# A change to a kernel

A Trainium2 kernel in raw Bass for eight cores. Each change is traced through the code before it is run; then its result is given, and at the end why.

## The inputs

The reference program's inputs, by name, type and shape, before any split over the cores:

~~~text
x: float32 [4, 512, 512]
ctx_1024: float32 [4, 512, 256]
g_xattn: float32 [2]
g_ffn: float32 [2]
L0_xattn_Wq: float32 [128, 256]
L0_xattn_bq: float32 [128]
L0_xattn_Wk: float32 [128, 256]
L0_xattn_bk: float32 [128]
L0_ffn_w_gate_up: float32 [4096, 512]
L0_ffn_w_down: float32 [512, 2048]
L1_xattn_Wq: float32 [512, 2048]
L1_xattn_Wk: float32 [256, 2048]
L1_xattn_Wv: float32 [256, 2048]
L1_xattn_Wo: float32 [2048, 512]
L1_xattn_gq: float32 [128]
L1_xattn_gk: float32 [128]
L1_ffn_gate_w: float32 [512, 8]
L1_ffn_w1: float32 [8, 512, 256]
L1_ffn_b1: float32 [8, 256]
L1_ffn_w2: float32 [8, 256, 512]
L1_ffn_b2: float32 [8, 512]
L1_ffn_shared_w1: float32 [512, 512]
L1_ffn_shared_b1: float32 [512]
L1_ffn_shared_w2: float32 [512, 512]
L1_ffn_shared_b2: float32 [512]
~~~

## The kernel

This version passes the check below. Parts that the changes do not touch are left out, as marked.

~~~python
from contextlib import ExitStack
import numpy as np
from concourse import mybir
F32 = mybir.dt.float32
F32R = mybir.dt.float32r
ALU = mybir.AluOpType
ACT = mybir.ActivationFunctionType
AX_X = mybir.AxisListType.X
CORES = 8
P = 128
B, S, D = 4, 512, 512
N = B * S // CORES
HALVES = S // N
T = N // P
SC = S // P
DC = D // P
CC = 256 // P
INTER = 2048
GCOLS = 256
IC = GCOLS // P
SWIGLU_GROUPS = INTER // GCOLS
H, HD = 16, 128
PAIRS = H // 2
QUADS = H // 4
E = 8
EXPERT_GROUPS = E + 2
EPS = 1e-5
B2_ROWS = 64 + E + 1
TILE = 1024
COL_BQ, COL_BK, COL_GQ, COL_GK, COL_B1 = 4, 5, 6, 7, 8
NCOL = COL_B1 + EXPERT_GROUPS * IC
RAW_SLOTS, RING = 3, 4
WARM_UP, KEEP_WARM = 9, (7, 1)
SWIGLU_FILL = {
# ... lines 35 to 43 left out
SWIGLU_ORDER = []
# ... lines 45 to 47 left out
EVAC_ORDER = []
# ... lines 49 to 62 left out
HEAD_FILL = [("V", 0, t) for t in range(4)] + [("V", 1, t) for t in range(4)] + [("K", 0, 0), ("K", 0, 1)]
HEAD_BANKS = [0, 1, 2, 3, 0, 1, 2, 3, 0, 1]
GAP_FILL = [("V", 2, t) for t in range(4)] + [("V", 3, t) for t in range(4)]
KV_TASKS = [x for x in HEAD_FILL + SWIGLU_ORDER + GAP_FILL if x[0] in ("K", "KT", "V")]
GAP_BANKS = [2, 3, 6, 7] + [2, 3, 6, 7, 3, 6, 0, 1]
KV_BANK = HEAD_BANKS + [2 + n % 2 for n in range(len(KV_TASKS) - len(HEAD_BANKS) - len(GAP_BANKS))] + GAP_BANKS
OUT_FIRST = {h: [(h - 1, t) for t in range(T)] for h in range(1, H)}
for _h, _late in ((9, []), (10, []), (11, []), (12, []), (13, [(8, 1), (9, 1)]), (14, [(10, 1)]), (15, [(11, 1)])):
    OUT_FIRST[_h] = [(_h - 1, 0)] + _late
OUT_EARLY, OUT_LAST = [(13, 1)], [(12, 1), (15, 0), (14, 1), (15, 1)]
OUT_ORDER = [x for h in range(1, H - 1) for x in OUT_FIRST[h]] + OUT_EARLY + OUT_FIRST[H - 1] + OUT_LAST
QUERY_LEAD = 3
FIRST_RELEASES = {h: [("Wq", h // 2 + 1)] for h in range(1, 12, 2)}
SECOND_RELEASES = {h: [("Wo", h // 2 - 1)] for h in range(3, 10, 2)}
FIRST_RELEASES[14] = [("Wo", 4), ("Wq", 7)]
SECOND_RELEASES[15] = [("Wo", 5)]
ATTENTION_TILES = [("Wq", 1)] + [x for p in range(2, PAIRS) for x in (("Wq", p), ("Wo", p - 2))] + [
    ("Wo", PAIRS - 2), ("Wo", PAIRS - 1)]
EXPERT_TILES = [("w1", 0)] + [x for g in range(1, EXPERT_GROUPS) for x in (("w1", g), ("w2", g - 1))] + [
    ("w2", EXPERT_GROUPS - 1)]
LAST_PARTS = [(t, slice(0, D)) for t in range(T - 1)] + [(T - 1, slice(n * D // 2, (n + 1) * D // 2)) for n in range(2)]
SWIGLU_TILES = [(x[0], x[1]) for x in SWIGLU_ORDER if x[0] in "gud" or (x[0] in ("K", "V") and x[2] == 3)]
TILES = [("V", 0), ("V", 1), ("K", 0)] + [x for x in SWIGLU_TILES if x != ("K", 0)] + [("V", 2), ("Wq", 0), ("V", 3)] + ATTENTION_TILES + EXPERT_TILES
TILE_AT = {tile: i for i, tile in enumerate(TILES)}
LO_ON_VECTOR = [tile[0] in ("g", "d", "w2") and tile != ("g", 0) or tile in (("V", 1), ("K", 1), ("K", 2), ("V", 2), ("u", 1)) for tile in TILES]
def lo_count(i):
    return LO_ON_VECTOR[:i + 1].count(LO_ON_VECTOR[i])
def wo_count(h, t):
    return OUT_ORDER.index((h, t)) + 1
def kv_at(task):
    return KV_TASKS.index(task)
def kv_done(n):
    return KV_BANK[:n + 1].count(KV_BANK[n])
def kv_count(kind, task):
    return [x[0] for x in KV_TASKS[:kv_at(task) + 1]].count(kind)
def three(nc, out, a_hi, a_lo, b_hi, b_lo, first, last):
    nc.tensor.matmul(out, a_hi, b_hi, start=first, stop=False)
    nc.tensor.matmul(out, a_hi, b_lo, start=False, stop=False)
    return nc.tensor.matmul(out, a_lo, b_hi, start=False, stop=last)
def expert_parts(g):
    return LAST_PARTS if g == EXPERT_GROUPS - 1 else [(t, slice(0, D)) for t in range(T)]
def f32(ap):
    return ap.bitcast(F32)
def build(nc, x_in, ctx_in, wa_in, wkv_in, wb_in, wc_in, wd_in, cols_in, gate_in, b2_in, out):
    ctx = ExitStack()
    with ctx:
        def sb(name, shape, dt=F32):
            return ctx.enter_context(nc.sbuf_tensor(name, shape, dt))
        def sem(name):
            return ctx.enter_context(nc.semaphore(name))
        X = sb("X", [P, T, D])
        XN = sb("XN", [P, T, D])
        P32 = XN
        RAW = sb("RAW", [P, RAW_SLOTS, TILE])
        SQ = sb("SQ", [P, 4 * (HD + 1)])
        SQ_K = SQ[:, :].rearrange("p (h d) -> p h d", h=4)
        IDENT = sb("IDENT", [P, P])
        COLS = sb("COLS", [P, NCOL])
        GATE_RAW = sb("GATE_RAW", [P, DC, E])
        B2_RAW = sb("B2_RAW", [B2_ROWS, D])
        TRI = sb("TRI", [P, E, E])
        TG = sb("TG", [P, 4])
        GQK = sb("GQK", [P, 1])
        ONE = sb("ONE", [P, 2])
        WARM = sb("WARM", [P, 2])
        ST = sb("ST", [P, T, 6])
        MV = sb("MV", [P, T, 2])
        VE = sb("VE", [P, T])
        RSTD = sb("RSTD", [P, T])
        SHIFT = sb("SHIFT", [P, T])
        NHALF = sb("NHALF", [P, 4 * SC])
        NMAX = sb("NMAX", [P, SC])
        SUMS = sb("SUMS", [P, SC])
        RSUM = sb("RSUM", [P, SC])
        NB = sb("NB", [P, T])
        SSK = sb("SSK", [P, SC, 4])
        RK = sb("RK", [P, SC, 4])
        VQ = sb("VQ", [P, 2 * T])
        SQ_Q = sb("SQ_Q", [P, 2, HD + 1])
        RQ = sb("RQ", [P, 2, 2, T])
        XTh = sb("XTh", [P, DC, N], F32R)
        XTl = sb("XTl", [P, DC, N], F32R)
        W_hi = sb("W_hi", [P, RING, TILE], F32R)
        W_lo = sb("W_lo", [P, RING, TILE], F32R)
        CP = sb("CTX_OR_PROBS", [P, 2, TILE], F32R)
        QH = sb("HIDDEN_OR_QUERIES", [P, 2, 512], F32R)
        KT = sb("KT", [P, H * 2 * S], F32R)
        V012 = sb("V012", [P, 3, 2, SC, 512], F32R)
        with nc.sbuf_tensor("WORK", [P, 4096], F32) as WORK:
            pass
        V3 = sb("V3", [P, 2, SC, 512], F32R)
        PS = ctx.enter_context(nc.psum_tensor("PS", [P, 8, 512], F32))
# ... lines 155 to 157 left out
        def keys(h):
            return KT[:, 2 * S * h:2 * S * h + S], KT[:, 2 * S * h + S:2 * S * (h + 1)]
        def values(q):
            v = V012[:, q] if q < 3 else V3
            return v[:, 0], v[:, 1]
# ... lines 163 to 171 left out
        kv_mm = sem("kv_mm")
        kv_free = {bank: sem(f"kv_free{bank}") for bank in (0, 1, 2, 3, 6, 7)}
# ... lines 174 to 179 left out
        q_mm, q_cp, q_pow, q_sq, qt_mm, q_hi, q_lo, vq, rq, s_mm, c_max, c_nb, c_exp, c_rsum, c_nrm, c_t_mm, c_t_hi, c_t_lo = (
            sem("c_" + n) for n in ("q_mm", "q_cp", "q_pow", "q_sq", "qt_mm", "q_hi", "q_lo", "vq", "rq", "s_mm", "max", "nb", "exp", "rsum", "nrm",
                                    "t_mm", "t_hi", "t_lo"))
        pv_mm, o_hi, o_lo, wo_mm, c_acc = (sem("c_" + n) for n in ("pv_mm", "o_hi", "o_lo", "wo_mm", "acc"))
        gate_ld, b2_zero, gate_hi, gate_lo, b2_hi, b2_lo, tri = (
            sem("d_" + n) for n in ("gate_ld", "b2_zero", "gate_hi", "gate_lo", "b2_hi", "b2_lo", "tri"))
        lgt_mm, lgt, lg_mm, lg, gate_exp, gate_step, gates, gt_mm, gt_hi, gt_lo = (
            sem("d_" + n) for n in ("lgt_mm", "lgt", "lg_mm", "lg", "gate_exp", "gate_step", "gates", "gt_mm", "gt_hi", "gt_lo"))
        e1_mm, e32, e_hi, e_lo, e2_mm, d_acc, stored = (
            sem("d_" + n) for n in ("e1_mm", "e32", "e_hi", "e_lo", "e2_mm", "acc", "stored"))
        def tile_source(tile):
            kind, k = tile
            if kind in ("K", "V"):
                return wkv_in[k, "KV".index(kind)]
            if kind in ("g", "u", "d"):
                return wb_in[k, "gud".index(kind)]
            if kind in ("Wq", "Wo"):
                return wc_in[k, ("Wq", "Wo").index(kind)]
            return wd_in[k, ("w1", "w2").index(kind)]
        def tile_done(tile):
            kind, k = tile
            return {"K": (kv_mm, 0), "V": (kv_mm, 0), "g": (g_mm, k + 1), "u": (u_mm, k + 1), "d": (d_mm, T * (k + 1)),
                    "Wq": (q_mm, 2 * k + 2), "Wo": (wo_mm, max(wo_count(2 * k + j, t) for j in range(2) for t in range(T)) if kind == "Wo" else 0), "w1": (e1_mm, IC * (k + 1)),
                    "w2": (e2_mm, T * (k + 1))}[kind] if kind not in ("K", "V") else (kv_mm, kv_at((kind, k, 3)) + 1)
        def raw_of(i):
            slot = (i + 2) % RAW_SLOTS
            return slot, (i + 2) // RAW_SLOTS + (slot > 0)
        def parts(tile):
            slot = TILE_AT[tile] % RING
            return W_hi[:, slot, :], W_lo[:, slot, :]
        def wait_tile(pe, tile):
            i = TILE_AT[tile]
            pe.wait_ge(w_lo[LO_ON_VECTOR[i]], lo_count(i))
        def tile_hi(act, i):
            slot, loads = raw_of(i)
            act.wait_ge(raw_ld[slot], 16 * loads)
            if i >= RING:
                act.wait_ge(*tile_done(TILES[i - RING]))
            nc.scalar.activation(W_hi[:, i % RING, :], RAW[:, slot, :], ACT.Copy).then_inc(w_hi, 1)
        def tile_lo(eng, ops, i):
            eng.wait_ge(w_hi, i + 1)
            ops.tensor_tensor(W_lo[:, i % RING, :], RAW[:, raw_of(i)[0], :], f32(W_hi[:, i % RING, :]),
                              ALU.subtract).then_inc(w_lo[LO_ON_VECTOR[i]], 1)
        def lo_after(eng, ops, tile):
            i = TILE_AT[tile] + RING
            if i < len(TILES) and LO_ON_VECTOR[i] == (ops is nc.vector):
                tile_lo(eng, ops, i)
        def tile_after(act, tile):
            i = TILE_AT[tile] + RING
            if i < len(TILES):
                tile_hi(act, i)
        MIX_BANK = 4
        LN_BANKS = [[2, 3], [6, 7], [4, 5], [4, 5]]
        HALF_BANKS = [5, 6]
        def ln_stats(dve, k, t):
            nc.vector.bn_stats(ST[:, t, :], X[:, t, :]).then_inc(ln_stat, 1)
            dve.wait_ge(ln_stat, T * k + t + 1)
            nc.vector.bn_aggr(MV[:, t, :], ST[:, t, :]).then_inc(ln_mv, 1)
        def ln_rsqrt(pool, k, t):
            pool.wait_ge(ln_mv, T * k + t + 1)
            nc.gpsimd.tensor_scalar(VE[:, t:t + 1], MV[:, t, 1:2], EPS, None, ALU.add).then_inc(ln_ve, 1)
            pool.wait_ge(ln_ve, T * k + t + 1)
            nc.gpsimd.tensor_tensor(RSTD[:, t:t + 1], VE[:, t:t + 1], NHALF[:, 0:1], ALU.pow).then_inc(ln_rstd, 1)
        def ln_minus_mean(pool, k, t):
            pool.wait_ge(ln_rstd, T * k + t + 1)
            nc.gpsimd.tensor_scalar(SHIFT[:, t:t + 1], MV[:, t, 0:1], RSTD[:, t:t + 1], -1.0, ALU.mult,
                                    ALU.mult).then_inc(ln_shift, 1)
        def ln_scale_scalar(act, t, shifts):
            act.wait_ge(ln_shift, shifts)
            nc.scalar.activation(XN[:, t, :], X[:, t, :], ACT.Identity, bias=SHIFT[:, t:t + 1],
                                 scale=RSTD[:, t:t + 1]).then_inc(ln_xn, 1)
        def ln_scale(dve, k, t):
            dve.wait_ge(ln_rstd, T * k + t + 1)
            nc.vector.tensor_scalar(XN[:, t, :], X[:, t, :], MV[:, t, 0:1], RSTD[:, t:t + 1], ALU.subtract,
                                    ALU.mult).then_inc(ln_xn, 1)
        def ln_transpose(pe, k, t):
            pe.wait_ge(ln_xn, T * k + t + 1)
            for c in range(DC):
                last = nc.tensor.transpose(PS[:, LN_BANKS[k][t], c * P:(c + 1) * P], XN[:, t, c * P:(c + 1) * P], IDENT[:, :])
            last.then_inc(ln_tr, 1)
        def ln_tile(k, t):
            rows = slice(t * P, (t + 1) * P)
            return PS[:, LN_BANKS[k][t], :].rearrange("p (c n) -> p c n", c=DC), XTh[:, :, rows], XTl[:, :, rows]
        def ln_hi_part(act, k, t):
            bank, hi, _ = ln_tile(k, t)
            act.wait_ge(ln_tr, T * k + t + 1)
            nc.scalar.activation(hi, bank, ACT.Copy).then_inc(ln_hi, 1)
        def ln_lo_part(dve, k, t):
            bank, hi, lo = ln_tile(k, t)
            dve.wait_ge(ln_hi, T * k + t + 1)
            nc.vector.tensor_tensor(lo, bank, f32(hi), ALU.subtract).then_inc(ln_lo, 1)
        def kv_products(pe, task, which):
# ... lines 272 to 274 left out
            for k in which:
# ... lines 276 to 278 left out
                    pe.wait_ge(w_hi, TILE_AT[(kind, q)] + 1)
                x, w = ((CTh, wh), (CTl, wh), (CTh, wl))[k]
                for c in range(CC):
                    last = nc.tensor.matmul(PS[:, KV_BANK[kv_at(task)], :], x[:, c, rows], w[:, c * 512:(c + 1) * 512],
                                            start=c == 0 and k == 0, stop=c == CC - 1 and k == 2)
            return last
        def ln_scale_half(dve, n):
            part = slice(n * 2 * P, (n + 1) * 2 * P)
            dve.wait_ge(ln_rstd, T * 4)
            nc.vector.tensor_scalar(XN[:, 1, part], X[:, 1, part], MV[:, 1, 0:1], RSTD[:, 1:2], ALU.subtract,
                                    ALU.mult).then_inc(ln_xn, 1)
        def ln_transpose_half(pe, n):
            pe.wait_ge(ln_xn, T * 3 + 2 + n)
            for c in (2 * n, 2 * n + 1):
                last = nc.tensor.transpose(PS[:, HALF_BANKS[n], c * P:(c + 1) * P], XN[:, 1, c * P:(c + 1) * P], IDENT[:, :])
            last.then_inc(ln_tr, 1)
        def ln_half(n):
            cs, rows = slice(2 * n, 2 * n + 2), slice(P, 2 * P)
            bank = PS[:, HALF_BANKS[n], :].rearrange("p (c n) -> p c n", c=DC)
            return bank[:, cs], XTh[:, cs, rows], XTl[:, cs, rows]
        def ln_hi_half(act, n):
            bank, hi, _ = ln_half(n)
            act.wait_ge(ln_tr, T * 3 + 2 + n)
            nc.scalar.activation(hi, bank, ACT.Copy).then_inc(ln_hi, 1)
        def ln_lo_half(dve, n):
            bank, hi, lo = ln_half(n)
            dve.wait_ge(ln_hi, T * 3 + 2 + n)
            nc.vector.tensor_tensor(lo, bank, f32(hi), ALU.subtract).then_inc(ln_lo, 1)
        def kv_tensor(pe, task):
            kind, q, t = task
            n = kv_at(task)
            bank = KV_BANK[n]
            if task in (("V", 0, 2), ("V", 0, 3)):
                pe.wait_ge(a_qk_lo, 3)
            if task in (("V", 1, 2), ("V", 1, 3)):
                pe.wait_ge(ln_lo, t - 1)
            if kv_done(n) > 1:
                pe.wait_ge(kv_free[bank], kv_done(n) - 1)
            if kind == "KT":
                for c in range(SC):
                    pe.wait_ge(k_norm, SC * q + c + 1)
                    last = nc.tensor.transpose(PS[:, bank, c * P:(c + 1) * P], K32[:, c, t * HD:(t + 1) * HD], IDENT[:, :])
            else:
                kv_products(pe, task, (0, 1))
                last = kv_products(pe, task, (2,))
            last.then_inc(kv_mm, 1)
        def kv_scalar(act, task):
            kind, q, t = task
            n = kv_at(task)
            act.wait_ge(kv_mm, n + 1)
            bank = PS[:, KV_BANK[n], :]
            if kind == "K":
                nc.scalar.activation(K32[:, t, :], bank, ACT.Copy).then_inc(kv_free[KV_BANK[n]], 1)
            elif kind == "KT":
                nc.scalar.activation(keys(4 * q + t)[0], bank, ACT.Copy, scale=GQK[:, 0:1]).then_inc(kt_hi, 1)
            else:
                nc.scalar.activation(values(q)[0][:, t, :], bank, ACT.Copy).then_inc(v_hi, 1)
        def k_square(act, q, t):
            at = kv_at(("K", q, t))
            act.wait_ge(kv_free[KV_BANK[at]], kv_done(at))
            if q or t:
                act.wait_ge(k_sum, SC * q + t)
            nc.scalar.activation(SQ_K[:, :, 0:HD], K32[:, t, :].rearrange("p (h d) -> p h d", h=4), ACT.Square).then_inc(k_pow, 1)
        def kv_vector(dve, task):
            kind, q, t = task
            n = kv_at(task)
            bank = PS[:, KV_BANK[n], :]
            if kind == "K":
                dve.wait_ge(k_pow, SC * q + t + 1)
                if q:
                    dve.wait_ge(k_rms, SC * (q - 1) + t + 1)
                if q == 0 and t == 0:
                    dve.wait_ge(k_eps, 1)
                nc.vector.tensor_reduce(SSK[:, t, :], SQ_K[:, :, :], AX_X, ALU.add).then_inc(k_sum, 1)
            elif kind == "KT":
                kh, kl = keys(4 * q + t)
                dve.wait_ge(kt_hi, kv_count("KT", task))
                nc.vector.scalar_tensor_tensor(kl, bank, GQK[:, 0:1], f32(kh), ALU.mult, ALU.subtract).then_inc(
                    kv_free[KV_BANK[n]], 1)
            else:
                vh, vl = values(q)
                dve.wait_ge(v_hi, kv_count("V", task))
                nc.vector.tensor_tensor(vl[:, t, :], bank, f32(vh[:, t, :]), ALU.subtract).then_inc(kv_free[KV_BANK[n]], 1)
        def k_scale(pool, q, t):
            n = SC * q + t + 1
            pool.wait_ge(k_sum, n)
            nc.gpsimd.tensor_tensor(RK[:, t, :], SSK[:, t, :], NHALF[:, 0:4], ALU.pow).then_inc(k_rms, 1)
            pool.wait_ge(k_rms, n)
            k = K32[:, t, :].rearrange("p (h d) -> p h d", h=4)
            nc.gpsimd.tensor_tensor(k, k, RK[:, t, :].unsqueeze(2).to_broadcast([P, 4, HD]), ALU.mult).then_inc(k_norm, 1)
        AP32 = WORK[:, 0:2048].rearrange("p (t n) -> p t n", t=SC)
        APTh = KT[:, 8192:10240].rearrange("p (c m) -> p c m", c=SC)
# ... lines 371 to 375 left out
        SIL = WORK[:, 0:512]
        Hh, Hl = (QH[:, k, :].rearrange("p (i n) -> p i n", i=IC) for k in range(2))
        Qh, Ql = (QH[:, k, :].rearrange("p (h n) -> p h n", h=2) for k in range(2))
        def head_parts(h):
            at = 2 * S * h
            return KT[:, at:at + N], KT[:, at + N:at + 2 * N]
        EH = [[KT[:, 2048 * s + 512 * k:2048 * s + 512 * (k + 1)].rearrange("p (i n) -> p i n", i=IC) for k in range(2)]
# ... lines 383 to 386 left out
        def expert_bank(g, n):
            return E2_BANK[g % 2] + n if n < T else E2_BANK[1 - g % 2]
        BIAS = [COLS[:, COL_BQ:COL_BQ + 1], COLS[:, COL_BK:COL_BK + 1]]
        QK_PARTS = [(0, slice(0, S), 2), (1, slice(0, S // 2), 3), (1, slice(S // 2, S), 0)]
        GATE_BANK, UP_BANK = [6, 4], [7, 5]
        Q_BANK, O_BANK, S_BANK, T_BANK = 2, 3, 4, 6
        LG_BANK, GT_BANK, E1_BANK, E2_BANK = 0, 1, [2, 3], [4, 6]
        E32 = [PS[:, bank, :] for bank in E1_BANK]
        Q32 = SQ
        LOG = SQ[:, 0:16].rearrange("p (t e) -> p t e", t=T)
        RANK = SQ[:, 16:32].rearrange("p (t e) -> p t e", t=T)
        GATES = SQ[:, 192:384].rearrange("p (t k e) -> p t k e", t=T, k=3)
        GS = SQ[:, 50:66].rearrange("p (t e) -> p t e", t=T)
        LGT = SQ[0:E, 128:128 + N]
        LMAX, GSUM = SQ[:, 66:68], SQ[:, 68:70]
        CMP, CEQ = (SQ[:, 192 + 128 * k:320 + 128 * k].rearrange("p (t e j) -> p t e j", t=T, e=E) for k in range(2))
        def load_context(eng, c):
            eng.dma_start(RAW[:, 0, c * S:(c + 1) * S], ctx_in[:, c * S:(c + 1) * S]).then_inc(ctx_ld[c], 16)
        with nc.Block() as block:
            @block.sync
            def _(sp):
# ... lines 408 to 412 left out
                for i, tile in enumerate(TILES):
                    if i == 1:
                        sp.dma_start(X[:, 0, :], x_in[0:P, :]).then_inc(x_ld[0], 16)
                        sp.wait_ge(ctx_lo, CC)
                    if i == 2:
                        sp.dma_start(X[:, 1, :], x_in[P:2 * P, :]).then_inc(x_ld[1], 16)
                        sp.wait_ge(wa_lo, 1)
                    if i >= RAW_SLOTS:
                        sp.wait_ge(w_lo[LO_ON_VECTOR[i - RAW_SLOTS]], lo_count(i - RAW_SLOTS))
                    sp.dma_start(RAW[:, raw_of(i)[0], :], tile_source(tile)).then_inc(raw_ld[raw_of(i)[0]], 16)
                    if tile == ("Wq", 0):
                        sp.dma_start(GATE_RAW[:, :, :], gate_in).then_inc(gate_ld, 16)
                        sp.wait_ge(b2_zero, 1)
                        for k in range(3):
                            sp.dma_start(B2_RAW[32 * k:32 * k + E + 1, :], b2_in).then_inc(gate_ld, 16)
                for n, (t, part) in enumerate(LAST_PARTS):
                    sp.wait_ge(d_acc, T * (EXPERT_GROUPS - 1) + n + 1)
# ... lines 430 to 432 left out
            def _(pool):
                nc.gpsimd.memset(IDENT[:, :], 0.0).then_inc(setup, 1)
                pool.wait_ge(setup, 1)
                nc.gpsimd.affine_select(out=IDENT[:, :], in_=IDENT[:, :], compare_op=ALU.not_equal, fill=1.0,
                                        base=0, pattern=[[-1, P]], channel_multiplier=1).then_inc(setup, 1)
                nc.gpsimd.memset(ONE[:, :], 1.0).then_inc(setup, 1)
                nc.gpsimd.memset(NHALF[:, :], -0.5).then_inc(setup, 1)
                pool.wait_ge(setup, 4)
                nc.gpsimd.memset(SQ_K[:, :, HD:HD + 1], HD * EPS).then_inc(k_eps, 1)
                nc.gpsimd.memset(SQ_Q[:, :, HD:HD + 1], HD * EPS).then_inc(vq, 1)
                nc.gpsimd.memset(B2_RAW[:, :], 0.0).then_inc(b2_zero, 1)
                nc.gpsimd.memset(TRI[:, :, :], 1.0).then_inc(tri, 1)
                pool.wait_ge(tri, 1)
                nc.gpsimd.affine_select(out=TRI[:, :, :], in_=TRI[:, :, :], compare_op=ALU.is_gt, fill=0.0, base=0,
                                        pattern=[[1, E], [-1, E]], channel_multiplier=0).then_inc(tri, 1)
                def tile_after(tile):
                    lo_after(pool, nc.gpsimd, tile)
                def query_rms(p):
                    pool.wait_ge(q_sq, T * (p + 1))
                    if p >= 2:
                        pool.wait_ge(c_exp, T * 2 * (p - 1))
                    nc.gpsimd.tensor_tensor(RQ[:, p % 2].rearrange("p h t -> p (h t)"), VQ[:, :], NHALF[:, 0:2 * T],
                                            ALU.pow).then_inc(rq, 1)
# ... lines 456 to 469 left out
                for kind, *which in EVAC_ORDER:
                    if kind == "K":
                        k_scale(pool, *which)
                    elif kind == "split":
                        if which[0] == ("d", SWIGLU_GROUPS - 2):
                            for t in range(T):
                                ln_rsqrt(pool, 2, t)
                            pool.wait_ge(ln_xn, T * 3)
                        tile_after(which[0])
                tile_after(("V", 2))
                query_rms(0)
                tile_after(("Wq", 0))
                tile_after(("V", 3))
                for h in range(H):
                    if h % 2 and h + 1 < H:
                        query_rms((h + 1) // 2)
# ... lines 486 to 490 left out
                tile_after(("Wo", PAIRS - 2))
                tile_after(("Wo", PAIRS - 1))
# ... lines 493 to 495 left out
            def _(act):
                load_context(act, 0)
                for c in range(CC):
                    act.wait_ge(ctx_ld[c], 16)
                    nc.scalar.activation(CTh[:, c, :], RAW[:, 0, c * S:(c + 1) * S], ACT.Copy).then_inc(ctx_hi, 1)
                act.wait_ge(cols_ld, 16)
                nc.scalar.activation(TG[:, :], COLS[:, 0:4], ACT.Tanh).then_inc(tanh_done, 1)
# ... lines 503 to 506 left out
                def attention_exp(t):
                    act.wait_ge(a_max, t + 1)
                    nc.scalar.activation(AP32[:, t, :], PS[:, 4 + t, :], ACT.Exp, bias=NMAX[:, t:t + 1],
                                         accum_out=SUMS[:, t:t + 1]).then_inc(a_exp, 1)
                def attention_hi(c):
                    act.wait_ge(a_t_mm, c + 1)
                    nc.scalar.activation(APTh[:, c, :], PS[:, 4 + c, :], ACT.Copy).then_inc(a_t_hi, 1)
                attention_exp(0)
                attention_exp(1)
# ... lines 516 to 545 left out
                def hidden_hi(g):
                    act.wait_ge(h32, g + 1)
                    if g:
                        act.wait_ge(d_mm, T * g)
                    nc.scalar.activation(QH[:, 0, :], PS[:, UP_BANK[g % 2], :], ACT.Copy).then_inc(h_hi, 1)
                for block_ in EVAC_ORDER:
                    kind, g = block_[:2]
# ... lines 553 to 569 left out
                def copy_queries(p, t):
                    act.wait_ge(q_mm, T * p + t + 1)
                    if p:
                        act.wait_ge(qt_mm, p)
                    pair = slice(t * 2 * HD, (t + 1) * 2 * HD)
                    nc.scalar.activation(Q32[:, pair], PS[:, Q_BANK, pair], ACT.Copy).then_inc(q_cp, 1)
                def square_queries(p, t):
                    act.wait_ge(q_cp, T * p + t + 1)
                    if p or t:
                        act.wait_ge(q_sq, T * p + t)
                    pair = slice(t * 2 * HD, (t + 1) * 2 * HD)
                    nc.scalar.activation(SQ_Q[:, :, 0:HD], Q32[:, pair].rearrange("p (j d) -> p j d", j=2), ACT.Square).then_inc(q_pow, 1)
                def split_queries(p):
                    act.wait_ge(qt_mm, p + 1)
                    if p:
                        act.wait_ge(s_mm, T * 2 * p)
                    nc.scalar.activation(QH[:, 0, :], PS[:, Q_BANK, :], ACT.Copy).then_inc(q_hi, 1)
                def exps(h, t):
                    act.wait_ge(c_nb, T * h + t + 1)
                    nc.scalar.activation(PS[:, S_BANK + t, :], PS[:, S_BANK + t, :], ACT.Exp, bias=NB[:, t:t + 1],
                                         scale=RQ[:, h // 2 % 2, h % 2, t:t + 1],
                                         accum_out=SUMS[:, t:t + 1]).then_inc(c_exp, 1)
                def head_hi(h):
                    act.wait_ge(pv_mm, h + 1)
                    nc.scalar.activation(head_parts(h)[0], PS[:, O_BANK, 0:N], ACT.Copy).then_inc(o_hi, 1)
                for task in GAP_FILL[:3]:
                    kv_scalar(act, task)
# ... lines 597 to 607 left out
                kv_scalar(act, GAP_FILL[6])
                exps(0, 0)
                exps(0, 1)
                kv_scalar(act, GAP_FILL[7])
                copy_queries(1, 0)
                square_queries(1, 0)
                for h in range(H):
                    if h:
                        head_hi(h - 1)
                    for j in range(2):
                        act.wait_ge(c_t_mm, 2 * h + j + 1)
                        if h and j == 0:
                            act.wait_ge(pv_mm, h)
                        nc.scalar.activation(CP[:, 0, 512 * j:512 * (j + 1)], PS[:, T_BANK + j, :], ACT.Copy).then_inc(c_t_hi, 1)
                    for tile in FIRST_RELEASES.get(h, []):
                        tile_after(act, tile)
# ... lines 624 to 630 left out
                    if h + 1 < H:
                        exps(h + 1, 1)
                    if h == 0:
                        copy_queries(1, 1)
                        square_queries(1, 1)
                    if h + QUERY_LEAD < H and h % 2:
                        copy_queries((h + QUERY_LEAD) // 2, 0)
                        square_queries((h + QUERY_LEAD) // 2, 0)
                    for tile in SECOND_RELEASES.get(h, []):
                        tile_after(act, tile)
                    if h % 2 == 0 and h + 2 < H:
                        split_queries(h // 2 + 1)
                    if h == 0:
                        tile_after(act, ("V", 3))
                    if h == 8:
                        act.wait_ge(gate_ld, 64)
                        act.wait_ge(s_mm, T * 7)
                        nc.scalar.activation(GWh, GATE_RAW[:, :, :], ACT.Copy).then_inc(gate_hi, 1)
                        nc.scalar.activation(B2, B2_RAW[:, :], ACT.Copy).then_inc(b2_hi, 1)
                head_hi(H - 1)
                act.wait_ge(warm, 2)
                nc.scalar.activation(WARM[:, 0:1], ONE[:, 0:1], ACT.Gelu).then_inc(warm, 1)
                tile_after(act, ("Wo", PAIRS - 2))
                def expert_hi(g):
                    act.wait_ge(e32, IC * (g + 1))
                    if g >= 2:
                        act.wait_ge(e2_mm, T * (g - 1))
                    nc.scalar.activation(EH[g % 2][0].rearrange("p i n -> p (i n)"), E32[g % 2], ACT.Copy).then_inc(e_hi, 1)
                ln_scale_scalar(act, 0, 3)
                ln_hi_part(act, 3, 0)
                for n in range(2):
                    ln_hi_half(act, n)
                tile_after(act, ("Wo", PAIRS - 1))
# ... lines 664 to 685 left out
            def _(dve):
# ... lines 687 to 702 left out
                def attention_max(t):
                    dve.wait_ge(a_e_mm, t + 1)
                    nc.vector.tensor_reduce(NMAX[:, t:t + 1], PS[:, 4 + t, :], AX_X, ALU.max, negate=True).then_inc(a_max, 1)
                def attention_norm(t):
                    dve.wait_ge(a_exp, t + 1)
                    nc.vector.reciprocal(RSUM[:, t:t + 1], SUMS[:, t:t + 1]).then_inc(a_rsum, 1)
                    dve.wait_ge(a_rsum, t + 1)
                    nc.vector.tensor_scalar(AP32[:, t, :], AP32[:, t, :], RSUM[:, t:t + 1], None, ALU.mult).then_inc(a_nrm, 1)
                def attention_lo(c):
                    dve.wait_ge(a_t_hi, c + 1)
                    nc.vector.tensor_tensor(APTl[:, c, :], PS[:, 4 + c, :], f32(APTh[:, c, :]), ALU.subtract).then_inc(a_t_lo, 1)
# ... lines 714 to 732 left out
                def residual(t, done, value, gate, acc, bank=0):
                    dve.wait_ge(done, value)
                    nc.vector.scalar_tensor_tensor(X[:, t, :], PS[:, bank + t, :], TG[:, gate:gate + 1], X[:, t, :], ALU.mult,
                                                   ALU.add).then_inc(acc, 1)
# ... lines 737 to 755 left out
                def hidden_lo(g):
                    dve.wait_ge(h_hi, g + 1)
                    nc.vector.tensor_tensor(QH[:, 1, :], PS[:, UP_BANK[g % 2], :], f32(QH[:, 0, :]), ALU.subtract).then_inc(h_lo, 1)
# ... lines 759 to 791 left out
                def query_sums(p, t):
                    n = T * p + t
                    dve.wait_ge(q_pow, n + 1)
                    if p and t == 0:
                        dve.wait_ge(rq, p)
                    if n == 0:
                        dve.wait_ge(vq, 1)
                    nc.vector.tensor_reduce(VQ.rearrange("p (j t) -> p t j", j=2)[:, t, :], SQ_Q[:, :, :], AX_X,
                                            ALU.add).then_inc(q_sq, 1)
                def queries_lo(p):
                    dve.wait_ge(q_hi, p + 1)
                    nc.vector.tensor_tensor(QH[:, 1, :], PS[:, Q_BANK, :], f32(QH[:, 0, :]), ALU.subtract).then_inc(q_lo, 1)
                def maximum(h, t):
                    n = T * h + t + 1
                    dve.wait_ge(s_mm, n)
                    nc.vector.tensor_reduce(NMAX[:, t:t + 1], PS[:, S_BANK + t, :], AX_X, ALU.max, negate=True).then_inc(c_max, 1)
                    dve.wait_ge(c_max, n)
                    if t == 0:
                        dve.wait_ge(rq, h // 2 + 1)
                    if h:
                        dve.wait_ge(c_exp, n - T)
                    nc.vector.tensor_scalar(NB[:, t:t + 1], NMAX[:, t:t + 1], RQ[:, h // 2 % 2, h % 2, t:t + 1], None,
                                            ALU.mult).then_inc(c_nb, 1)
                def normalise(h):
                    for t in range(T):
                        n = T * h + t + 1
                        dve.wait_ge(c_exp, n)
                        nc.vector.reciprocal(RSUM[:, t:t + 1], SUMS[:, t:t + 1]).then_inc(c_rsum, 1)
                        dve.wait_ge(c_rsum, n)
                        if h and t == 0:
                            dve.wait_ge(c_t_mm, 2 * h)
                        nc.vector.tensor_scalar(P32[:, t, :], PS[:, S_BANK + t, :], RSUM[:, t:t + 1], None, ALU.mult).then_inc(c_nrm, 1)
                def probs_lo(h, j):
                    half = slice(512 * j, 512 * (j + 1))
                    dve.wait_ge(c_t_hi, 2 * h + j + 1)
                    nc.vector.tensor_tensor(CP[:, 1, half], PS[:, T_BANK + j, :], f32(CP[:, 0, half]),
                                            ALU.subtract).then_inc(c_t_lo, 1)
                def head_lo(h):
                    dve.wait_ge(o_hi, h + 1)
                    hi, lo = head_parts(h)
                    nc.vector.tensor_tensor(lo, PS[:, O_BANK, 0:N], f32(hi), ALU.subtract).then_inc(o_lo, 1)
                query_sums(0, 0)
                kv_vector(dve, GAP_FILL[4])
# ... lines 835 to 838 left out
                    maximum(0, t)
                normalise(0)
                kv_vector(dve, GAP_FILL[6])
                kv_vector(dve, GAP_FILL[7])
                query_sums(1, 0)
                for h in range(H):
                    if h:
                        head_lo(h - 1)
                    probs_lo(h, 0)
                    if h == 0:
                        probs_lo(0, 1)
                    if h + 1 < H:
# ... lines 851 to 853 left out
                        probs_lo(h, 1)
                    if h + 1 < H:
                        normalise(h + 1)
                    if h + QUERY_LEAD < H:
                        query_sums((h + QUERY_LEAD) // 2, (h + 1) % 2)
                    if h % 2 == 0 and h + 2 < H:
                        queries_lo(h // 2 + 1)
                    if h == 8:
                        dve.wait_ge(gate_hi, 1)
                        nc.vector.tensor_tensor(GWl, GATE_RAW[:, :, :], f32(GWh), ALU.subtract).then_inc(gate_lo, 1)
                        dve.wait_ge(b2_hi, 1)
                        nc.vector.tensor_tensor(B2[B2_LO], B2_RAW[B2_LO, :], f32(B2[B2_LO]), ALU.subtract).then_inc(b2_lo, 1)
                head_lo(H - 1)
                for t in range(T):
# ... lines 868 to 878 left out
                def step(ins):
                    steps[0] += 1
                    ins.then_inc(gate_step, 1)
                    dve.wait_ge(gate_step, steps[0])
# ... lines 883 to 896 left out
                def gate_weights():
                    dve.wait_ge(gate_exp, 1)
                    step(nc.vector.tensor_tensor(RANK, LOG, RANK, ALU.mult))
                    step(nc.vector.memset(GATES, 0.0))
                    step(nc.vector.tensor_reduce(GSUM, RANK, AX_X, ALU.add))
                    step(nc.vector.reciprocal(LMAX, GSUM))
                    nc.vector.memset(GATES[:, :, :, E:E + 1], 1.0)
                    thrice = [P, T, 3, E]
                    step(nc.vector.tensor_tensor(GATES[:, :, :, 0:E], RANK.unsqueeze(2).to_broadcast(thrice),
                                                 LMAX.unsqueeze(2).unsqueeze(3).to_broadcast(thrice), ALU.mult))
                    step(nc.vector.tensor_scalar(GS, GATES[:, :, 0, 0:E], TG[:, 3:4], None, ALU.mult))
                    nc.vector.tensor_copy(GSUM, LMAX).then_inc(gates, 1)
                def expert_lo(g):
                    dve.wait_ge(e_hi, g + 1)
                    nc.vector.tensor_tensor(EH[g % 2][1].rearrange("p i n -> p (i n)"), E32[g % 2],
                                            f32(EH[g % 2][0].rearrange("p i n -> p (i n)")), ALU.subtract).then_inc(e_lo, 1)
                def add_expert(g):
                    for n, (t, part) in enumerate(expert_parts(g)):
                        dve.wait_ge(e2_mm, T * g + n + 1)
                        if g:
                            dve.wait_ge(d_acc, T * (g - 1) + t + 1)
                        gate = TG[:, 3:4] if g in (0, EXPERT_GROUPS - 1) else GS[:, t, g - 1:g]
                        nc.vector.scalar_tensor_tensor(X[:, t, part], PS[:, expert_bank(g, n), part], gate, X[:, t, part],
                                                       ALU.mult, ALU.add).then_inc(d_acc, 1)
# ... lines 921 to 935 left out
            def _(pe):
                def keep_warm(products, bank):
                    for _ in range(products):
                        nc.tensor.matmul(PS[:, bank, 0:P], IDENT[:, :], IDENT[:, :], start=True, stop=True)
# ... lines 940 to 1001 left out
                for block_ in SWIGLU_ORDER:
# ... lines 1003 to 1017 left out
                    if g >= 2:
                        pe.wait_ge(silu if kind == "g" else h_lo, g - 1)
                    bank = (GATE_BANK if kind == "g" else UP_BANK)[g % 2]
                    for i in range(IC):
                        for c in range(DC):
                            w = slice(c * GCOLS + i * P, c * GCOLS + (i + 1) * P)
                            last = three(nc, PS[:, bank, i * N:(i + 1) * N], wh[:, w], wl[:, w], XTh[:, c, :], XTl[:, c, :],
                                         c == 0, c == DC - 1)
                    last.then_inc(g_mm if kind == "g" else u_mm, 1)
                def queries(p, t):
                    if t:
                        pe.wait_ge(q_cp, T * p + t)
                    elif p:
                        pe.wait_ge(q_lo, p)
                    wait_tile(pe, ("Wq", p))
                    wh, wl = parts(("Wq", p))
                    rows = slice(t * P, (t + 1) * P)
                    for c in range(DC):
                        w = slice(c * 2 * HD, (c + 1) * 2 * HD)
                        last = three(nc, PS[:, Q_BANK, t * 2 * HD:(t + 1) * 2 * HD], XTh[:, c, rows], XTl[:, c, rows], wh[:, w],
                                     wl[:, w], c == 0, c == DC - 1)
                    last.then_inc(q_mm, 1)
                def queries_t(p):
                    pe.wait_ge(q_cp, T * (p + 1))
                    for j in range(2):
                        for t in range(T):
                            last = nc.tensor.transpose(PS[:, Q_BANK, j * N + t * P:j * N + (t + 1) * P],
                                                       Q32[:, (2 * t + j) * HD:(2 * t + j + 1) * HD], IDENT[:, :])
                    last.then_inc(qt_mm, 1)
                def scores(h):
                    kh, kl = keys(h)
                    pe.wait_ge(q_lo, h // 2 + 1)
                    for t in range(T):
                        if h:
                            pe.wait_ge(c_nrm, T * (h - 1) + t + 1)
                        rows = slice(t * P, (t + 1) * P)
                        three(nc, PS[:, S_BANK + t, :], Qh[:, h % 2, rows], Ql[:, h % 2, rows], kh, kl, True, True).then_inc(s_mm, 1)
                def probs_t(h):
                    for j in range(2):
                        if h:
                            pe.wait_ge(c_t_lo, 2 * (h - 1) + j + 1)
                        for c in range(2):
                            for t in range(T):
                                if j == 0:
                                    pe.wait_ge(c_nrm, T * h + t + 1)
                                last = nc.tensor.transpose(PS[:, T_BANK + j, c * N + t * P:c * N + (t + 1) * P],
                                                           P32[:, t, (2 * j + c) * P:(2 * j + c + 1) * P], IDENT[:, :])
                        last.then_inc(c_t_mm, 1)
                def heads_out(h):
                    vh, vl = values(h // 4)
                    d = slice(h % 4 * HD, (h % 4 + 1) * HD)
                    if h:
                        pe.wait_ge(o_lo, h)
                    else:
                        pe.wait_ge(kv_free[O_BANK], KV_BANK.count(O_BANK))
                    for c in range(SC):
                        pe.wait_ge(c_t_lo, 2 * h + c // 2 + 1)
                        last = three(nc, PS[:, O_BANK, 0:N], vh[:, c, d], vl[:, c, d], PTh[:, c, :], PTl[:, c, :], c == 0,
                                     c == SC - 1)
                    last.then_inc(pv_mm, 1)
                def out_product(h, t):
                    wait_tile(pe, ("Wo", h // 2))
                    wh, wl = parts(("Wo", h // 2))
                    w = slice(h % 2 * D, (h % 2 + 1) * D)
                    pe.wait_ge(o_lo, h + 1)
                    if h == 0:
                        pe.wait_ge(kv_free[t], KV_BANK.count(t))
                    rows = slice(t * P, (t + 1) * P)
                    hi, lo = head_parts(h)
                    three(nc, PS[:, t, :], hi[:, rows], lo[:, rows], wh[:, w], wl[:, w], h == 0, h == H - 1).then_inc(wo_mm, 1)
                for task in GAP_FILL[:3]:
                    kv_tensor(pe, task)
                for t in range(T):
                    ln_transpose(pe, 2, t)
                kv_tensor(pe, GAP_FILL[3])
                pe.wait_ge(kv_free[Q_BANK], KV_BANK.count(Q_BANK))
                for t in range(T):
                    pe.wait_ge(ln_lo, T * 2 + t + 1)
# ... lines 1096 to 1098 left out
                pe.wait_ge(b_acc, T)
                kv_tensor(pe, GAP_FILL[6])
                scores(0)
                kv_tensor(pe, GAP_FILL[7])
                queries(1, 0)
                for bank in (T_BANK, T_BANK + 1):
                    pe.wait_ge(kv_free[bank], KV_BANK.count(bank))
                for h in range(H):
                    if h == H - 1:
                        for product in OUT_EARLY:
                            out_product(*product)
                    probs_t(h)
                    if h + 1 < H:
                        scores(h + 1)
                    if h + QUERY_LEAD < H:
                        queries((h + QUERY_LEAD) // 2, (h + 1) % 2)
                    for product in OUT_FIRST.get(h, []):
                        out_product(*product)
                    if h == 0:
                        heads_out(0)
                    if h % 2 == 0 and h + 2 < H:
                        queries_t(h // 2 + 1)
                    if h:
                        heads_out(h)
                for product in OUT_LAST:
                    out_product(*product)
                def expert_in(g):
                    wait_tile(pe, ("w1", g))
                    if g >= 2:
                        pe.wait_ge(e_lo, g - 1)
                    wh, wl = parts(("w1", g))
                    for i in range(IC):
                        for c in range(DC):
                            w = slice(c * GCOLS + i * P, c * GCOLS + (i + 1) * P)
                            last = three(nc, PS[:, E1_BANK[g % 2], i * N:(i + 1) * N], wh[:, w], wl[:, w], XTh[:, c, :],
                                         XTl[:, c, :], c == 0, c == DC - 1)
                        last.then_inc(e1_mm, 1)
# ... lines 1136 to 1205 left out
    def chunks(w, n):
        return w.reshape(n, P, -1).transpose(1, 0, 2).reshape(P, -1)
# ... lines 1208 to 1232 left out
def kernel(**inputs):
    import concourse.bacc as bacc
    from concourse.bass_utils import run_bass_kernel_spmd
    nc = bacc.Bacc("TRN2", target_bir_lowering=False, num_devices=CORES)
    cores = layout(inputs)
    args = [nc.dram_tensor(k, v.shape, mybir.dt.from_np(v.dtype), kind="ExternalInput").ap() for k, v in cores[0].items()]
    out = nc.dram_tensor("out", (N, D), F32, kind="ExternalOutput").ap()
    build(nc, *args, out)
    results = run_bass_kernel_spmd(nc, cores, core_ids=list(range(CORES))).results
    return np.concatenate([r["out"] for r in results]).reshape(B, S, D)
~~~

## The check

Each version is built for the chip and then run in the instruction-level simulator with its race detector on. The run must end, and the outputs must be finite and agree with the reference within bounds. A version can fail by a data race, a semaphore race, a deadlock, NaN or inf, wrong values, a read of memory that it has not written, or a refusal by the build. The simulator fills memory that was never written with NaN and refuses most reads of bytes that still belong to an earlier tile.

## Change 1, to the kernel above

~~~diff
--- before.py
+++ after.py
@@ -119,6 +119,8 @@
         IDENT = sb("IDENT", [P, P])
         COLS = sb("COLS", [P, NCOL])
         GATE_RAW = sb("GATE_RAW", [P, DC, E])
+        with nc.sbuf_tensor("LAST_ROWS", [P, 2, CC, P], F32R) as LAST_ROWS:
+            pass
         B2_RAW = sb("B2_RAW", [B2_ROWS, D])
         TRI = sb("TRI", [P, E, E])
         TG = sb("TG", [P, 4])
@@ -181,6 +183,7 @@
             sem("c_" + n) for n in ("q_mm", "q_cp", "q_pow", "q_sq", "qt_mm", "q_hi", "q_lo", "vq", "rq", "s_mm", "max", "nb", "exp", "rsum", "nrm",
                                     "t_mm", "t_hi", "t_lo"))
         pv_mm, o_hi, o_lo, wo_mm, c_acc = (sem("c_" + n) for n in ("pv_mm", "o_hi", "o_lo", "wo_mm", "acc"))
+        last_rows = sem("last_rows")
         gate_ld, b2_zero, gate_hi, gate_lo, b2_hi, b2_lo, tri = (
             sem("d_" + n) for n in ("gate_ld", "b2_zero", "gate_hi", "gate_lo", "b2_hi", "b2_lo", "tri"))
         lgt_mm, lgt, lg_mm, lg, gate_exp, gate_step, gates, gt_mm, gt_hi, gt_lo = (
@@ -279,7 +282,8 @@
                     pe.wait_ge(w_hi, TILE_AT[(kind, q)] + 1)
                 x, w = ((CTh, wh), (CTl, wh), (CTh, wl))[k]
                 for c in range(CC):
-                    last = nc.tensor.matmul(PS[:, KV_BANK[kv_at(task)], :], x[:, c, rows], w[:, c * 512:(c + 1) * 512],
+                    stationary = LAST_ROWS[:, k % 2, c, :] if task == GAP_FILL[7] else x[:, c, rows]
+                    last = nc.tensor.matmul(PS[:, KV_BANK[kv_at(task)], :], stationary, w[:, c * 512:(c + 1) * 512],
                                             start=c == 0 and k == 0, stop=c == CC - 1 and k == 2)
             return last
         def ln_scale_half(dve, n):
@@ -308,6 +312,8 @@
             kind, q, t = task
             n = kv_at(task)
             bank = KV_BANK[n]
+            if task == GAP_FILL[7]:
+                pe.wait_ge(last_rows, 1)
             if task in (("V", 0, 2), ("V", 0, 3)):
                 pe.wait_ge(a_qk_lo, 3)
             if task in (("V", 1, 2), ("V", 1, 3)):
@@ -391,6 +397,8 @@
         GATE_BANK, UP_BANK = [6, 4], [7, 5]
         Q_BANK, O_BANK, S_BANK, T_BANK = 2, 3, 4, 6
         LG_BANK, GT_BANK, E1_BANK, E2_BANK = 0, 1, [2, 3], [4, 6]
+        def query_bank(p, t):
+            return O_BANK if (p, t) == (1, 1) else Q_BANK
         E32 = [PS[:, bank, :] for bank in E1_BANK]
         Q32 = SQ
         LOG = SQ[:, 0:16].rearrange("p (t e) -> p t e", t=T)
@@ -422,6 +430,7 @@
                     sp.dma_start(RAW[:, raw_of(i)[0], :], tile_source(tile)).then_inc(raw_ld[raw_of(i)[0]], 16)
                     if tile == ("Wq", 0):
                         sp.dma_start(GATE_RAW[:, :, :], gate_in).then_inc(gate_ld, 16)
+                    if tile == ("Wo", 2):
                         sp.wait_ge(b2_zero, 1)
                         for k in range(3):
                             sp.dma_start(B2_RAW[32 * k:32 * k + E + 1, :], b2_in).then_inc(gate_ld, 16)
@@ -440,7 +449,6 @@
                 pool.wait_ge(setup, 4)
                 nc.gpsimd.memset(SQ_K[:, :, HD:HD + 1], HD * EPS).then_inc(k_eps, 1)
                 nc.gpsimd.memset(SQ_Q[:, :, HD:HD + 1], HD * EPS).then_inc(vq, 1)
-                nc.gpsimd.memset(B2_RAW[:, :], 0.0).then_inc(b2_zero, 1)
                 nc.gpsimd.memset(TRI[:, :, :], 1.0).then_inc(tri, 1)
                 pool.wait_ge(tri, 1)
                 nc.gpsimd.affine_select(out=TRI[:, :, :], in_=TRI[:, :, :], compare_op=ALU.is_gt, fill=0.0, base=0,
@@ -472,6 +480,8 @@
                         k_scale(pool, *which)
                     elif kind == "split":
                         if which[0] == ("d", SWIGLU_GROUPS - 2):
+                            nc.gpsimd.tensor_copy(LAST_ROWS[:, :, :, :], CP.rearrange("p k (c n) -> p k c n", c=CC)[:, :, :, 3 * P:S]).then_inc(
+                                last_rows, 1)
                             for t in range(T):
                                 ln_rsqrt(pool, 2, t)
                             pool.wait_ge(ln_xn, T * 3)
@@ -479,6 +489,8 @@
                 tile_after(("V", 2))
                 query_rms(0)
                 tile_after(("Wq", 0))
+                pool.wait_ge(kv_mm, kv_at(GAP_FILL[7]) + 1)
+                nc.gpsimd.memset(B2_RAW[:, :], 0.0).then_inc(b2_zero, 1)
                 tile_after(("V", 3))
                 for h in range(H):
                     if h % 2 and h + 1 < H:
@@ -572,7 +584,7 @@
                     if p:
                         act.wait_ge(qt_mm, p)
                     pair = slice(t * 2 * HD, (t + 1) * 2 * HD)
-                    nc.scalar.activation(Q32[:, pair], PS[:, Q_BANK, pair], ACT.Copy).then_inc(q_cp, 1)
+                    nc.scalar.activation(Q32[:, pair], PS[:, query_bank(p, t), pair], ACT.Copy).then_inc(q_cp, 1)
                 def square_queries(p, t):
                     act.wait_ge(q_cp, T * p + t + 1)
                     if p or t:
@@ -608,9 +620,9 @@
                 kv_scalar(act, GAP_FILL[6])
                 exps(0, 0)
                 exps(0, 1)
-                kv_scalar(act, GAP_FILL[7])
                 copy_queries(1, 0)
                 square_queries(1, 0)
+                copy_queries(1, 1)
                 for h in range(H):
                     if h:
                         head_hi(h - 1)
@@ -631,14 +643,15 @@
                     if h + 1 < H:
                         exps(h + 1, 1)
                     if h == 0:
-                        copy_queries(1, 1)
+                        split_queries(1)
                         square_queries(1, 1)
+                        kv_scalar(act, GAP_FILL[7])
                     if h + QUERY_LEAD < H and h % 2:
                         copy_queries((h + QUERY_LEAD) // 2, 0)
                         square_queries((h + QUERY_LEAD) // 2, 0)
                     for tile in SECOND_RELEASES.get(h, []):
                         tile_after(act, tile)
-                    if h % 2 == 0 and h + 2 < H:
+                    if h and h % 2 == 0 and h + 2 < H:
                         split_queries(h // 2 + 1)
                     if h == 0:
                         tile_after(act, ("V", 3))
@@ -839,11 +852,12 @@
                     maximum(0, t)
                 normalise(0)
                 kv_vector(dve, GAP_FILL[6])
-                kv_vector(dve, GAP_FILL[7])
                 query_sums(1, 0)
                 for h in range(H):
                     if h:
                         head_lo(h - 1)
+                    if h == 1:
+                        kv_vector(dve, GAP_FILL[7])
                     probs_lo(h, 0)
                     if h == 0:
                         probs_lo(0, 1)
@@ -854,9 +868,11 @@
                         probs_lo(h, 1)
                     if h + 1 < H:
                         normalise(h + 1)
+                    if h == 0:
+                        queries_lo(1)
                     if h + QUERY_LEAD < H:
                         query_sums((h + QUERY_LEAD) // 2, (h + 1) % 2)
-                    if h % 2 == 0 and h + 2 < H:
+                    if h and h % 2 == 0 and h + 2 < H:
                         queries_lo(h // 2 + 1)
                     if h == 8:
                         dve.wait_ge(gate_hi, 1)
@@ -1025,7 +1041,10 @@
                                          c == 0, c == DC - 1)
                     last.then_inc(g_mm if kind == "g" else u_mm, 1)
                 def queries(p, t):
-                    if t:
+                    bank = query_bank(p, t)
+                    if bank == O_BANK:
+                        pe.wait_ge(kv_free[O_BANK], KV_BANK.count(O_BANK))
+                    elif t:
                         pe.wait_ge(q_cp, T * p + t)
                     elif p:
                         pe.wait_ge(q_lo, p)
@@ -1034,7 +1053,7 @@
                     rows = slice(t * P, (t + 1) * P)
                     for c in range(DC):
                         w = slice(c * 2 * HD, (c + 1) * 2 * HD)
-                        last = three(nc, PS[:, Q_BANK, t * 2 * HD:(t + 1) * 2 * HD], XTh[:, c, rows], XTl[:, c, rows], wh[:, w],
+                        last = three(nc, PS[:, bank, t * 2 * HD:(t + 1) * 2 * HD], XTh[:, c, rows], XTl[:, c, rows], wh[:, w],
                                      wl[:, w], c == 0, c == DC - 1)
                     last.then_inc(q_mm, 1)
                 def queries_t(p):
@@ -1069,7 +1088,7 @@
                     if h:
                         pe.wait_ge(o_lo, h)
                     else:
-                        pe.wait_ge(kv_free[O_BANK], KV_BANK.count(O_BANK))
+                        pe.wait_ge(q_cp, 2 * T)
                     for c in range(SC):
                         pe.wait_ge(c_t_lo, 2 * h + c // 2 + 1)
                         last = three(nc, PS[:, O_BANK, 0:N], vh[:, c, d], vl[:, c, d], PTh[:, c, :], PTl[:, c, :], c == 0,
@@ -1099,8 +1118,8 @@
                 pe.wait_ge(b_acc, T)
                 kv_tensor(pe, GAP_FILL[6])
                 scores(0)
-                kv_tensor(pe, GAP_FILL[7])
                 queries(1, 0)
+                queries(1, 1)
                 for bank in (T_BANK, T_BANK + 1):
                     pe.wait_ge(kv_free[bank], KV_BANK.count(bank))
                 for h in range(H):
@@ -1110,13 +1129,15 @@
                     probs_t(h)
                     if h + 1 < H:
                         scores(h + 1)
-                    if h + QUERY_LEAD < H:
+                    if h and h + QUERY_LEAD < H:
                         queries((h + QUERY_LEAD) // 2, (h + 1) % 2)
                     for product in OUT_FIRST.get(h, []):
                         out_product(*product)
                     if h == 0:
+                        queries_t(1)
+                        kv_tensor(pe, GAP_FILL[7])
                         heads_out(0)
-                    if h % 2 == 0 and h + 2 < H:
+                    if h and h % 2 == 0 and h + 2 < H:
                         queries_t(h // 2 + 1)
                     if h:
                         heads_out(h)
~~~

### Trace

1. The hunks in order.
 - `LAST_ROWS` `[P, 2, CC, P]` F32R is opened and closed at once, just before `B2_RAW`.
 - New semaphore `last_rows`.
 - `kv_products` takes its stationary operand from `LAST_ROWS` for `GAP_FILL[7]`, and `kv_tensor` waits `last_rows` ≥ 1.
 - `query_bank`: (1,1) goes to bank 3, all others to bank 2.
 - SP: the three `B2_RAW` loads move from tile `("Wq", 0)` to `("Wo", 2)`.
 - Pool: the `B2_RAW` memset moves behind a `kv_mm` wait, and a copy of part of `CP` is added.
 - ACT: `copy_queries(1, 1)` moves before the loop; `split_queries(1)` and `kv_scalar(GAP_FILL[7])` move inside h = 0.
 - DVE: `kv_vector(GAP_FILL[7])` moves to h = 1; `queries_lo(1)` precedes `query_sums(1, 1)`.
 - PE: `queries(1, 1)` moves before the loop, `GAP_FILL[7]` follows `queries_t(1)` in h = 0, and `heads_out(0)` waits `q_cp` ≥ 4.

2. Space and alias. `LAST_ROWS` holds 2·2·128·4 = 2048 bytes per partition. `B2_RAW` holds 512·4 = 2048 bytes, reserved on all partitions. Released at once, the first lies under the second exactly and does not reach `TRI`, the same construction as `WORK` under `V3`. The two uses therefore need ordering in time.

3. Contents of the copy. `CP.rearrange("p k (c n) -> p k c n", c=CC)[:, :, :, 3 * P:S]` has shape 128×2×2×128 with n = 512, columns 384..511. `GAP_FILL[7]` is ("V", 3, 3), whose row block is 384..511. The list `((CTh, wh), (CTl, wh), (CTh, wl))[k]` with `k % 2` selects 0, 1, 0: hi, lo, hi. The definitions of `CTh` and `CTl` and the start of `kv_products` are left out; the printed shapes are consistent with the two halves of `CP`. GpSimd copies SBUF to SBUF with equal dtypes, so no PSUM operand is involved. Its output is F32R, as with the Pool writes of `W_lo`.

4. Is the context written before Pool copies it? SP executes `sp.wait_ge(ctx_lo, CC)` before loading tile 1. `tile_hi` of tile 1 waits that load, and Pool's `tile_lo` and `k_scale` calls before this late split wait on results beyond it. The copy follows the last context write through those semaphores.

5. Can ACT overwrite `CP` while the copy still reads? ACT's first probability write waits `c_t_mm` ≥ 1. That comes from `probs_t(0)`, which waits `c_nrm`, from `normalise(0)`, which waits `c_exp`, from `exps(0, t)`, which waits `c_nb`, from `maximum`, which waits `rq` ≥ 1. Pool's `query_rms(0)` sends `rq`, behind the copy. The Trainium skill's GPSIMD page warns that consecutive Pool instructions are no barrier between cores. Yet each core is FIFO and an instruction completes only when all eight are done, so completion of the `rq` instruction implies the copy is complete. DVE writes `CP[:, 1]` only after `c_t_hi`, later still.

6. Does the memset reach `LAST_ROWS` too early? Pool executes `pool.wait_ge(kv_mm, kv_at(GAP_FILL[7]) + 1)`. This task is last in `KV_TASKS`, its increment sits on its last matmul, and the TensorE page states that matmuls end in program order. The memset follows every read. PE reads after `last_rows` ≥ 1, sent once by the copy, at the one `("d", SWIGLU_GROUPS - 2)` split. SP's DMAs follow `b2_zero`; row groups 0–8, 32–40 and 64–72 are disjoint, and `gate_ld` still totals 16 + 48 = 64 before ACT reads at h = 8.

7. Could Pool's new wait close a cycle? Let `Wq0` be tile j: V3 is j+1, Wq1 j+2, Wq2 j+3, Wo0 j+4, Wq3 j+5, Wo1 j+6, Wq4 j+7, Wo2 j+8. Before the wait Pool has passed its split calls, which cover j+2 where it is Pool's, and handled j+3 and j+4. PE reaches `GAP_FILL[7]` needing Wq1 and V3 only. After the wait come Wq3's lo part and `query_rms(1)`; neither is needed before that task. Wq3's hi part already waits `tile_done(("V", 3))`, the same `kv_mm` value. SP at j+8 waits for the lo part of j+5, which Pool issues after the memset, so `b2_zero` adds no cycle.

8. Bank 3. `GAP_BANKS` ends 2,3,6,7,3,6,0,1, so `GAP_FILL[4]` is the last KV user of bank 3 and `GAP_FILL[7]` uses bank 1. `queries(1, 1)` waits the full `kv_free[3]`, then writes columns 256..511. `copy_queries(1, 1)` waits `q_mm` ≥ 4 and `qt_mm` ≥ 1 and reads the same columns. `heads_out(0)` waits `q_cp` ≥ 2·T = 4, the count after that copy, so no TensorE write meets the ACT read.

9. Bank 2 and the query buffers. `queries(1, 0)` waits `q_lo` ≥ 1. `queries_t(1)` waits `q_cp` ≥ 4, covering both copies into `Q32`. `split_queries(1)` waits `qt_mm` ≥ 2 and `s_mm` ≥ 4; `scores(1)` precedes `queries_t(1)` on PE. `queries_lo(1)` waits `q_hi` ≥ 2, and `queries(2, 0)` and `scores(2)` wait `q_lo` ≥ 2. A middle trip, h = 2, still issues `queries_t(2)`, `split_queries(2)`, `queries_lo(2)`; at h = 14 the guard `h + 2 < H` stops all three.

10. Is there a loop between ACT and DVE in trip 0? ACT performs the `CP` copies, the exps of head 1, `split_queries(1)`, `square_queries(1, 1)`, `kv_scalar(GAP_FILL[7])`. DVE performs the `probs_lo` calls, `normalise(1)`, `queries_lo(1)`, `query_sums(1, 1)`. The square waits `q_sq` ≥ 3, from `query_sums(1, 0)` before the loop; the sum waits `q_pow` ≥ 4. Lines 624–630 and 851–853 are left out, unchanged. Each printed wait points to an earlier action.

11. Bank 1. `kv_scalar` waits `kv_mm`, then `kv_vector` waits `v_hi` and increments `kv_free[1]` in DVE trip 1, after `head_lo(0)`. `head_lo(0)` needs `heads_out(0)`, issued in PE trip 0. PE trip 1 runs `probs_t(1)`, `scores(2)`, `queries(2, 0)`, then `out_product(0, 1)`, which waits the full `kv_free[1]`. DVE needs nothing from PE beyond `heads_out(0)` for that increment. `V3` is first read by head 12, far later.

12. V order is kept: `GAP_FILL[7]` stays last on PE, ACT and DVE, so the `v_hi` and `kv_mm` counts match their waits. `W_hi` and `W_lo` of V3 stay until `tile_done` at the same `kv_mm` value.

13. Forecast: the version should pass. The riskiest new access is the PE read of `LAST_ROWS` under `B2_RAW`, bounded by `pe.wait_ge(last_rows, 1)` and Pool's `kv_mm` wait. The remaining doubt lies in the left-out lines and the Pool-queue order of step 5.

Verdict before the run: it passes the check (chance of passing: 84 in 100).

### Result

The version passed the check. It also gave the right result on a Trainium2 chip.

## Why change 1 passed

A near version failed with a data race:

~~~text
RaceCondition: Single-core race (core 0)
WRITE(CTX_OR_PROBS) without proper synchronization with prior op READ(CTX_OR_PROBS) which is PE instruction #914, but this WRITE is only synchronized with PE instructions through #895.
Prior Instruction I-3421 :  PE Matmult wait:S[w_lo_pool]>=13 out=[dt.float32@PS_set+512:[[4096, 128], [1, 512]]] in=[dt.float32r@W_lo_set:[[4096, 128], [1, 512]], dt.float32r@CTX_OR_PROBS_set+384:[[2048, 128], [1, 128]]] start_tensor_calc=False stop_tensor_calc=False tile_size=(128, 128) tile_position=(0, 0) 
[cut]
~~~

From that version to this one (the hunks that bear on the fault; 2 others are left out):

~~~diff
--- before.py
+++ after.py
@@ -120,4 +120,6 @@
         COLS = sb("COLS", [P, NCOL])
         GATE_RAW = sb("GATE_RAW", [P, DC, E])
+        with nc.sbuf_tensor("LAST_ROWS", [P, 2, CC, P], F32R) as LAST_ROWS:
+            pass
         B2_RAW = sb("B2_RAW", [B2_ROWS, D])
         TRI = sb("TRI", [P, E, E])
@@ -182,4 +184,5 @@
                                     "t_mm", "t_hi", "t_lo"))
         pv_mm, o_hi, o_lo, wo_mm, c_acc = (sem("c_" + n) for n in ("pv_mm", "o_hi", "o_lo", "wo_mm", "acc"))
+        last_rows = sem("last_rows")
         gate_ld, b2_zero, gate_hi, gate_lo, b2_hi, b2_lo, tri = (
             sem("d_" + n) for n in ("gate_ld", "b2_zero", "gate_hi", "gate_lo", "b2_hi", "b2_lo", "tri"))
@@ -280,5 +283,6 @@
                 x, w = ((CTh, wh), (CTl, wh), (CTh, wl))[k]
                 for c in range(CC):
-                    last = nc.tensor.matmul(PS[:, KV_BANK[kv_at(task)], :], x[:, c, rows], w[:, c * 512:(c + 1) * 512],
+                    stationary = LAST_ROWS[:, k % 2, c, :] if task == GAP_FILL[7] else x[:, c, rows]
+                    last = nc.tensor.matmul(PS[:, KV_BANK[kv_at(task)], :], stationary, w[:, c * 512:(c + 1) * 512],
                                             start=c == 0 and k == 0, stop=c == CC - 1 and k == 2)
             return last
@@ -309,4 +313,6 @@
             n = kv_at(task)
             bank = KV_BANK[n]
+            if task == GAP_FILL[7]:
+                pe.wait_ge(last_rows, 1)
             if task in (("V", 0, 2), ("V", 0, 3)):
                 pe.wait_ge(a_qk_lo, 3)
@@ -475,4 +481,6 @@
                     elif kind == "split":
                         if which[0] == ("d", SWIGLU_GROUPS - 2):
+                            nc.gpsimd.tensor_copy(LAST_ROWS[:, :, :, :], CP.rearrange("p k (c n) -> p k c n", c=CC)[:, :, :, 3 * P:S]).then_inc(
+                                last_rows, 1)
                             for t in range(T):
                                 ln_rsqrt(pool, 2, t)
@@ -482,4 +490,6 @@
                 query_rms(0)
                 tile_after(("Wq", 0))
+                pool.wait_ge(kv_mm, kv_at(GAP_FILL[7]) + 1)
+                nc.gpsimd.memset(B2_RAW[:, :], 0.0).then_inc(b2_zero, 1)
                 tile_after(("V", 3))
                 for h in range(H):
~~~

`GAP_FILL[7]` now runs on PE after `probs_t(0)`, and that order is the weak spot. In trip 0 ACT overwrites `CP[:, 0, ...]` once `c_t_mm` counts the transposes, and nothing makes that write wait for PE instructions after them.

In the near version the task still reads its context from `x[:, c, rows]`. The message names such a read, #914: `CTX_OR_PROBS` at offset 384, output at PS+512 (bank 1), with PE ordered only through #895. The writer is cut off, but offset 384 lies in `CP[:, 0]`, and of the printed writes to `CP` after the context only ACT's copy covers it; DVE writes `CP[:, 1, half]`.

The passing version reads `LAST_ROWS[:, k % 2, c, :]` instead. Pool fills that buffer with columns 384..511 at the `("d", SWIGLU_GROUPS - 2)` split, ahead of `query_rms(0)`. ACT's first probability write descends from `rq`, so it comes after the copy; `pe.wait_ge(last_rows, 1)` orders the reads behind it. `LAST_ROWS` shares its 2048 bytes per partition with `B2_RAW`, and Pool's `kv_mm` wait keeps the memset behind the reads.

In the kernel before the change, `kv_tensor(pe, GAP_FILL[7])` came before `probs_t(0)`, so `c_t_mm` also covered the context reads. The rule that decides is in the message: a write must be ordered after the last earlier read of those bytes.

The trace in hindsight. The forecast was right. Steps 5 and 6 decided it: the copy leaves `CP` before ACT may write, and the memset follows the last `LAST_ROWS` read. Recounted: 2048 bytes for both buffers, `gate_ld` 64, `q_mm` 4, `q_cp` 4, `s_mm` 4 and tile offsets up to j+8 all agree. Steps 3, 4 and 10 lean on left-out lines (the start of `kv_products`, the `CTh`/`CTl` definitions, `EVAC_ORDER`, parts of the head loop). The pass settles the doubt about those lines for the simulator; the chip run also gave the right result with the Pool order of step 5, though one run does not prove that order.

To carry over. When a matmul moves later on its queue, past the instruction whose semaphore releases its operand's buffer, check that the overwrite still waits for that matmul. If a copy replaces the read, check its order against both the overwrite and any aliased buffer.
